# A change to a kernel

A Trainium2 kernel in raw Bass. Each change is traced through the code before it is run; then its result is given, and at the end why.

## The inputs

From the reference program:

~~~python
kernel_name = 'mk_conv_preact_d4_conv_nhwc256_r4_08f536'
~~~

The reference program's inputs, by name, type and shape:

~~~text
x: float32 [8, 16, 16, 64]
L0_conv_weight: float32 [144, 16, 16]
L0_conv_bias: float32 [16, 16]
L0_conv_gamma: float32 [16]
L0_conv_beta: float32 [16]
L0_conv_alpha: float32 [1]
L1_conv_Wq: float32 [64, 64]
L1_conv_Wk: float32 [64, 64]
L1_conv_Wv: float32 [64, 64]
L1_conv_w_lr: float32 [64]
L1_conv_w_forget: float32 [64]
L1_conv_w_eta: float32 [64]
L1_conv_w1_0: float32 [64, 128]
L1_conv_w2_0: float32 [128, 64]
L1_conv_w1_1: float32 [64, 128]
L1_conv_w2_1: float32 [128, 64]
L2_conv_W_qkv: float32 [192, 64]
L3_conv_in_w: float32 [64, 192]
L3_conv_in_b: float32 [192]
L3_conv_out_w: float32 [64, 64]
L3_conv_out_b: float32 [64]
L3_conv_gamma: float32 [64]
L3_conv_beta: float32 [64]
~~~

## The kernel

This version passes the check below. Parts that the changes do not touch are left out, as marked.

~~~python
from contextlib import ExitStack
import numpy as np
import concourse.bass as bass
from concourse import mybir
F32 = mybir.dt.float32
BF16 = mybir.dt.bfloat16
ALU = mybir.AluOpType
ACT = mybir.ActivationFunctionType
AX_X = mybir.AxisListType.X
B, H, W, C = 8, 16, 16, 64
BH, J = 2, 4
HW = H * W
POS = J * HW
NT = 2 * POS
P = 128
E1 = 128
NS = H
TOK = B * W
NK = 9
PADW = H + 6
NHD = 8
BANK = 512
GEPS = 1e-5
GC = 0.044715
GS = float(np.sqrt(2.0 / np.pi))
FILL = (1, 1, 1, 2)
UP_BANKS = ((0, 1, 3, 7), (0, 1, 2, 3))
POOL_SET = {"inv512": 1, "xpad": 2, "zero": 3, "bd": 10, "kv": 12, "scan": 16}
GRAD_SCALE = 2.0 / (W * C)
MAX_LR = 0.1
CONST_COLS = {}
def _const_layout():
    at = 0
    for name, width in (("ident", P), ("pair_half", P), ("sum16", P), ("ones64", P), ("dup64", P), ("head_sel", BH * NHD),
                        ("center_neg", C), ("center_neg_t", P), ("block_j", J), ("half_sel", 2 * P), ("tok_sel", J * P), ("gate_scale", 2),
                        ("eps", 1)):
        CONST_COLS[name] = (at, at + width)
        at += width
    return at
NCONST = _const_layout()
PARAM_COLS = {}
def _param_layout():
    at = 0
    for name, width in (("conv_bias", 2), ("conv_gamma", 2), ("conv_beta", 2), ("conv_alpha", 1), ("wk", P), ("wv", P),
                        ("wq", P), ("gates", 6), ("mats_e", 3 * C), ("w1_0", E1), ("attn_q", P),
                        ("attn_k", P), ("attn_v", P), ("scan_w", 3 * P), ("scan_b", 3), ("out_w", P), ("out_b", 1),
                        ("ln_gamma", 1), ("ln_beta", 1)):
        PARAM_COLS[name] = (at, at + width)
        at += width
    return at
NPARAM = _param_layout()
def conv_attn_scan_kernel(nc, xs_d, band_d, const_d, param_d, out_d):
    ctx = ExitStack()
    with ctx:
        def sb(name, shape):
            return ctx.enter_context(nc.sbuf_tensor(name, shape, F32))
        sems = {}
        def sem(name):
            if name not in sems:
                sems[name] = ctx.enter_context(nc.semaphore(name))
            return sems[name]
        ps = ctx.enter_context(nc.psum_tensor("ps", [P, 8, BANK], F32))
        psf = ps[:, :, :].rearrange("p b n -> p (b n)")
        const = sb("const_sb", [P, NCONST])
        param = sb("param_sb", [P, NPARAM])
        def cst(name, rows=P):
            a, b = CONST_COLS[name]
            return const[0:rows, a:b]
        def par(name):
            a, b = PARAM_COLS[name]
            return param[:, a:b]
        ident = cst("ident")
        def carve(arena):
            at = [0]
            def take(*dims):
                n = int(np.prod(dims))
                flat = arena[:, at[0]:at[0] + n]
                at[0] += n
                if len(dims) == 1:
                    return flat
                names = "abc"[:len(dims)]
                return flat.rearrange(f"p ({' '.join(names)}) -> p {' '.join(names)}", **dict(zip(names, dims)))
            return take
# ... lines 84 to 110 left out
        kbd = sb("kbd", [P, NS * TOK])
# ... lines 112 to 123 left out
        we = mem_cols(3, 8 * C)
        w10 = mem_cols(J * E1)
        wd = mem_cols(3, J * E1)
# ... lines 127 to 130 left out
        act_u = sb("act_u", [P, 2, P])
# ... lines 132 to 138 left out
        z_g = sb("z_g", [P, 2, P])
        h1bd = sb("h1bd", [P, P])
        h1mv = sb("h1mv", [P, P])
        h1_tok = sb("h1_tok", [P, P])
        spread_now = sb("spread_now", [P, J])
        k_inv = sb("k_inv", [P, 2 * J * BH])
        q_inv = sb("q_inv", [P, 2 * J * BH])
        rbd = sb("rbd", [P, P])
        dhbd = sb("dhbd", [P, P])
        dz = sb("dz", [P, 2, P])
        u_tok = sb("u_tok", [P, 2, P])
        dz_tok = sb("dz_tok", [P, 2, P])
        k_fbd = mem_cols(BANK)
        h1_fbd = mem_cols(BANK)
        r_fbd = mem_cols(BANK)
        dh_fbd = mem_cols(BANK)
        wme = sb("wme", [P, 3, C])
        wms = sb("wms", [P, 3, C])
        w11s = sb("w11s", [P, 2, C])
        w10s = sb("w10s", [P, E1])
        w10m = sb("w10m", [P, E1])
        w11m = sb("w11m", [P, E1])
# ... lines 161 to 172 left out
        ROW = W * (H + 1)
# ... lines 174 to 193 left out
        NWC = 4
        def seq_w(buf, lo, hi):
            return buf[:, :].rearrange("p (b w s) -> p b s w", w=W, s=H + 1)[:, lo:hi, 1:H + 1, :]
        def seq_b(buf, n):
            return buf[:, :].rearrange("p (w h s) -> p s h w", w=W, h=H)[:, 1 + 2 * n:3 + 2 * n]
        def seqs_b(buf, wc):
            n = W // NWC * H * (B + 1)
            return buf[:, wc * n:(wc + 1) * n]
        def bhw(ap, n=B):
            return ap.rearrange("p (b h w) -> p b h w", b=n, h=H)
        def halves(buf_cols, b2):
            return buf_cols.rearrange("p (j g w) -> p j g w", j=J, g=BH)[64 * b2:64 * b2 + 64, :, b2, :]
        def shifted(buf, n):
            dy, dx = 3 * (n // 3), 3 * (n % 3)
            return buf[:, :, dy:dy + H, dx:dx + W]
        block = ctx.enter_context(nc.Block())
        @block.sync
        def _(sp):
            sp.dma_start(xs[:, :, :], xs_d).then_inc(sem("x_in"), 16)
            sp.dma_start(const[:, :], const_d).then_inc(sem("const_in"), 16)
            sp.dma_start(band[:, :], band_d).then_inc(sem("band_in"), 16)
            sp.dma_start(param[:, :], param_d).then_inc(sem("param_in"), 16)
            for q in range(2):
                sp.wait_ge(sem("xo_ready"), q + 1)
                sp.dma_start(out_d[:, q, :, :], xo[:, q, :, :]).then_inc(sem("out_done"), 16)
            sp.wait_ge(sem("out_done"), 32)
        @block.gpsimd
        def _(pool):
            pool.memset(inv512[:, :], 1.0 / 512.0).then_inc(sem("pool_set"), 1)
            pool.memset(xpad[:, :, :, :], 0.0).then_inc(sem("pool_set"), 1)
            pool.memset(zero[:, :], 0.0).then_inc(sem("pool_set"), 1)
            pool.memset(kbd[:, :], 0.0).then_inc(sem("pool_set"), 1)
            pool.memset(vbd[:, :], 0.0).then_inc(sem("pool_set"), 1)
            pool.memset(h1bd[:, :], 0.0).then_inc(sem("pool_set"), 1)
            pool.memset(rbd[:, :], 0.0).then_inc(sem("pool_set"), 1)
            pool.memset(dhbd[:, :], 0.0).then_inc(sem("pool_set"), 1)
            pool.memset(r_fbd[:, :], 0.0).then_inc(sem("pool_set"), 1)
            pool.memset(u_tok[:, 1, :], 0.0).then_inc(sem("pool_set"), 1)
            pool.memset(kpad[:, :, :, :], 0.0).then_inc(sem("pool_set"), 1)
            pool.memset(vpad[:, :, :, :], 0.0).then_inc(sem("pool_set"), 1)
            pool.wait_ge(sem("q_inv"), 1)
            pool.tensor_copy(hf[:, :].rearrange("p (n c) -> p n c", c=C),
                             q_inv[:, :].unsqueeze(2).broadcast_to([P, 2 * J * BH, C])).then_inc(sem("q_spread"), 1)
            pool.wait_ge(sem("const_in"), 16)
            pool.wait_ge(sem("coef_ready"), 1)
            with pool.Fori(0, NS) as t:
                pool.wait_ge(sem("g10"), t + 1)
                pool.wait_ge(sem("ktok_ready"), 2)
                pool.tensor_copy(keep_now[:, 0:8], keep_e[:, bass.ts(t, 8)]).then_inc(sem("keep_now"), 1)
                pool.tensor_copy(keep_now[:, 8:12], keep_d[:, bass.ts(t, J)]).then_inc(sem("keep_now"), 1)
                pool.tensor_tensor(spread_now[:, :], cst("block_j"), lrh[:, bass.ds(t, 1)].broadcast_to([P, J]),
                                   ALU.mult).then_inc(sem("keep_now"), 1)
                pool.wait_ge(sem("keep_now"), 3 * t + 3)
                pool.wait_ge(sem("ktok_ready"), 2)
                pool.tensor_tensor(k_fbd[:, :].rearrange("p (j n) -> p j n", j=J),
                                   ktok[:, bass.ts(t, P)].unsqueeze(1).broadcast_to([P, J, P]),
                                   spread_now[:, :].unsqueeze(2).broadcast_to([P, J, P]), ALU.mult).then_inc(sem("k_fbd"), 1)
                def kept_part(m, new, done):
                    pool.wait_ge(sem(new), t + 1)
                    pool.tensor_tensor(qe[:, m, :].rearrange("p (b d) -> p b d", b=8),
                                       we[:, m, :].rearrange("p (b d) -> p b d", b=8),
                                       keep_now[:, 0:8].unsqueeze(2).broadcast_to([P, 8, C]),
                                       ALU.mult).then_inc(sem(done), 1)
                kept_part(1, "w11_new", "q_11")
                kept_part(2, "w21_new", "q_21")
                pool.wait_ge(sem("h1_ready"), t + 1)
                pool.wait_ge(sem("v_ready"), 2)
                pool.tensor_tensor(h1mv[:, :], h1bd[:, :], vbd[:, bass.ts(t, P)], ALU.subtract).then_inc(sem("h1mv"), 1)
                kept_part(0, "w20_new", "q_20")
                pool.wait_ge(sem("w10_new"), t + 1)
                pool.tensor_tensor(q10[:, :].rearrange("p (j e) -> p j e", j=J), w10[:, :].rearrange("p (j e) -> p j e", j=J),
                                   keep_now[:, 8:12].unsqueeze(2).broadcast_to([P, J, E1]),
                                   ALU.mult).then_inc(sem("q_10"), 1)
                pool.wait_ge(sem("h1_tok"), t + 1)
                pool.tensor_tensor(h1_fbd[:, :].rearrange("p (j n) -> p j n", j=J),
                                   h1_tok[:, :].unsqueeze(1).broadcast_to([P, J, P]),
                                   spread_now[:, :].unsqueeze(2).broadcast_to([P, J, P]), ALU.mult).then_inc(sem("h1_fbd"), 1)
            pool.wait_ge(sem("aq_ready"), 1)
            pool.wait_ge(sem("ak_ready"), 1)
# ... lines 273 to 295 left out
        def _(act):
# ... lines 297 to 299 left out
            act.wait_ge(sem("gvar0"), 1)
            act.activation(gst[:, 3, :], gst[:, 2, :], ACT.Sqrt, bias=cst("eps")).then_inc(sem("gstd0"), 1)
            act.wait_ge(sem("cvar"), 1)
            act.activation(csm[:, 2, :], csm[:, 1, :], ACT.Sqrt, bias=cst("eps")).then_inc(sem("cstd"), 1)
            act.wait_ge(sem("caff"), 1)
            for m in range(2):
                act.activation(relu_p[:, m, :], ps[:, m, :], ACT.Relu, bias=csm[:, 5, m:m + 1], scale=csm[:, 4, m:m + 1])
                act.activation(relu_n[:, m, :], ps[:, m, :], ACT.Relu, bias=csm[:, 7, m:m + 1],
                               scale=csm[:, 6, m:m + 1]).then_inc(sem("relu"), 1)
            act.wait_ge(sem("x1_tp"), 1)
            act.activation(xc[:, :], psf[:, 2 * BANK:4 * BANK], ACT.Copy).then_inc(sem("x1_ready"), 1)
            act.wait_ge(sem("nvar"), 1)
            act.activation(nsm[:, 2, :], nsm[:, 1, :], ACT.Sqrt, bias=cst("eps")).then_inc(sem("nstd"), 1)
            act.preload_act_table_set("gelu_apprx_tanh_and_others")
            act.wait_ge(sem("gate_done"), 1)
            act.activation(gates[:, :], psf[0:6, 0:POS], ACT.Tanh, scale=0.5).then_inc(sem("gate_sig"), 1)
            act.wait_ge(sem("kq_done"), 1)
            act.activation(sq[:, :, :], ps[:, 2:4, :], ACT.Square).then_inc(sem("kq_sq"), 1)
            act.preload_act_table_set("sqrt_and_others")
            act.activation(kraw[:, :], psf[:, 2 * BANK:4 * BANK], ACT.Copy).then_inc(sem("kraw"), 1)
            act.wait_ge(sem("kq_sum"), 1)
            act.activation(k_inv[:, :], ps[:, 6, 0:2 * J * BH], ACT.Sqrt).then_inc(sem("kq_norm"), 1)
            act.wait_ge(sem("kq_done"), 2)
            act.activation(sq[:, :, :], ps[:, 4:6, :], ACT.Square).then_inc(sem("kq_sq"), 1)
            act.activation(qraw[:, :], psf[:, 4 * BANK:6 * BANK], ACT.Copy).then_inc(sem("qraw"), 1)
            act.wait_ge(sem("kq_sum"), 2)
            act.activation(q_inv[:, :], ps[:, 6, 2 * J * BH:4 * J * BH], ACT.Sqrt).then_inc(sem("kq_norm"), 1)
            act.preload_act_table_set("gelu_apprx_tanh_and_others")
            act.wait_ge(sem("pool_set"), POOL_SET["bd"] - 2)
            act.wait_ge(sem("v_done"), 1)
            for b2 in range(BH):
                act.activation(vbd[:, :].rearrange("p (t j g w) -> p g t j w", t=NS, j=J, g=BH)[64 * b2:64 * b2 + 64, b2],
                               psf[64 * b2:64 * b2 + 64, 4 * BANK:6 * BANK].rearrange("p (j t w) -> p t j w", j=J, t=NS),
                               ACT.Copy).then_inc(sem("v_ready"), 1)
            for half, bank in ((0, 6), (1, 4)):
                act.wait_ge(sem("ktok_tp"), half + 1)
                act.activation(ktok[:, half * POS:(half + 1) * POS], psf[:, bank * BANK:(bank + 2) * BANK], ACT.Copy)\
                   .then_inc(sem("ktok_ready"), 1)
            with act.Fori(0, NS) as t:
                def hidden(i, done, ready, kept):
                    act.wait_ge(sem(done), t + 1)
                    act.activation(act_u[:, i, :], ps[:, 4, P * i:P * i + P], ACT.Gelu_apprx_tanh).then_inc(sem(ready), 1)
                    act.activation(z_sq[:, i, :], ps[:, 4, P * i:P * i + P], ACT.Square)
                    act.activation(z_cp[:, i, :], ps[:, 4, P * i:P * i + P], ACT.Copy).then_inc(sem(kept), 1)
                def tanh(i, y, th):
                    act.wait_ge(sem(y), t + 1)
                    act.activation(z_t[:, i, :], z_y[:, i, :], ACT.Tanh, scale=GS * GC).then_inc(sem(th), 1)
                def tanh_sq(i, th, t2):
                    act.wait_ge(sem(th), t + 1)
                    act.activation(z_t2[:, i, :], z_t[:, i, :], ACT.Square).then_inc(sem(t2), 1)
                def turned(m, bank, tp, cp):
                    act.wait_ge(sem(tp), t + 1)
                    act.activation(wd[:, m, :], ps[:, bank, :], ACT.Copy).then_inc(sem(cp), 1)
                def token_rows(out, bank, col, tp, done):
                    act.wait_ge(sem(tp), t + 1)
                    act.activation(out, ps[:, bank, col:col + P], ACT.Copy).then_inc(sem(done), 1)
                hidden(0, "z0_done", "u0_ready", "z0_kept")
                turned(1, 7, "w11_tp", "w11_d")
                token_rows(u_tok[:, 0, :], 7, P, "u0_tp", "u0_tok")
                tanh(0, "y0", "tanh0")
                turned(2, 6, "w21_tp", "w21_d")
                tanh_sq(0, "tanh0", "t2_0")
                hidden(1, "z1_done", "u1_ready", "z1_kept")
                turned(0, 6, "w20_tp", "w20_d")
                token_rows(h1_tok[:, :], 7, 0, "h1_tp", "h1_tok")
                tanh(1, "y1", "tanh1")
                tanh_sq(1, "tanh1", "t2_1")
                token_rows(u_tok[:, 1, :], 7, P, "u1_tp", "u1_tok")
                token_rows(dz_tok[:, 1, :], 6, 2 * P, "dz1_tp", "dz1_tok")
                token_rows(dz_tok[:, 0, :], 6, 3 * P, "dz0_tp", "dz0_tok")
            act.wait_ge(sem("wm_tp"), 1)
            act.activation(w10m[:, :], ps[:, 4, 0:E1], ACT.Copy, scale=1.0 / B).then_inc(sem("wm_ready"), 1)
            for i in range(2):
                for n in range(4):
                    act.wait_ge(sem("zf_done"), 4 * i + n + 1)
                    act.activation(uf[:, n * BANK:(n + 1) * BANK], ps[:, UP_BANKS[i][n], :], ACT.Gelu_apprx_tanh).then_inc(sem("uf_ready"), 1)
                if i == 0:
                    act.wait_ge(sem("wm_tp"), 2)
                    act.activation(w11m[:, :], ps[:, 6, 0:E1], ACT.Copy).then_inc(sem("wm_ready"), 1)
            act.wait_ge(sem("nvar"), 2)
            act.activation(nsm[:, 2, :], nsm[:, 1, :], ACT.Sqrt, bias=cst("eps")).then_inc(sem("nstd"), 1)
            act.wait_ge(sem("aqkv_done"), 1)
            act.activation(aq[:, :], psf[:, 0:2 * BANK], ACT.Copy).then_inc(sem("aq_ready"), 1)
            act.wait_ge(sem("pool_set"), POOL_SET["kv"])
            act.wait_ge(sem("aqkv_done"), 3)
            act.activation(vpad[:, :, 3:3 + H, 3:3 + W], bhw(psf[:, 4 * BANK:6 * BANK], J), ACT.Copy).then_inc(sem("av_ready"), 1)
            act.wait_ge(sem("sub_ready"), 1)
            act.activation(att[:, :, :], att[:, :, :], ACT.Exp, scale=float((C // NHD) ** -0.5)).then_inc(sem("exp_done"), 1)
            act.wait_ge(sem("att_ready"), 1)
            for n in range(NK):
                if n >= 2:
                    act.wait_ge(sem("att_tp"), n - 1)
                act.activation(attx[n % 2][:, :].rearrange("p (h d) -> p h d", d=C // NHD),
                               att[:, n, :].unsqueeze(2).broadcast_to([P, P, C // NHD]), ACT.Copy).then_inc(sem("attx_ready"), 1)
            act.wait_ge(sem("nvar"), 3)
            act.activation(nsm[:, 2, :], nsm[:, 1, :], ACT.Sqrt, bias=cst("eps")).then_inc(sem("nstd"), 1)
            act.preload_act_table_set("sigmoid_and_others")
            act.wait_ge(sem("pool_set"), POOL_SET["scan"])
# ... lines 398 to 406 left out
            for n in range(4):
# ... lines 408 to 410 left out
                act.wait_ge(sem("inp_ready"), n + 1)
                act.activation(seq_b(inp_b, n), seq_w(inp, 2 * n, 2 * n + 2), ACT.Copy).then_inc(sem("inp_b"), 1)
            act.preload_act_table_set("sqrt_and_others")
            for n in range(4):
# ... lines 415 to 417 left out
            act.wait_ge(sem("yvar"), 4)
            act.activation(yv[:, :], yv[:, :], ACT.Sqrt, scale=1.0 / C, bias=cst("eps")).then_inc(sem("ystd"), 1)
        @block.vector
        def _(dve):
            linked = [0]
            def link(ins):
                linked[0] += 1
                ins.then_inc(sem("dve_link"), 1)
                dve.wait_ge(sem("dve_link"), linked[0])
# ... lines 427 to 433 left out
            def group_cols(row):
                return gst[:, row, :].rearrange("p (b g) -> p b g", b=B).unsqueeze(3).broadcast_to([P, B, C // 2, 2])
# ... lines 436 to 491 left out
               .then_inc(sem("w10_new"), 1)
# ... lines 493 to 513 left out
            for b2 in range(BH):
                s = slice(64 * b2, 64 * b2 + 64)
                last = dve.tensor_tensor(kbd[:, :].rearrange("p (t j g w) -> p g t j w", t=NS, j=J, g=BH)[s, b2],
                                         kraw[s, :].rearrange("p (j t w) -> p t j w", j=J, t=NS),
                                         psf[s, 0:2 * BANK].rearrange("p (j t w) -> p t j w", j=J, t=NS), ALU.mult)
            last.then_inc(sem("kbd_ready"), 1)
            dve.wait_ge(sem("kq_norm"), 2)
            link(dve.tensor_scalar(q_inv[:, :], q_inv[:, :], 1e-12, None, ALU.max))
# ... lines 522 to 525 left out
            dve.wait_ge(sem("m_zero"), 3)
            dve.wait_ge(sem("g10"), 1)
            dve.wait_ge(sem("coef_ready"), 1)
            with dve.Fori(0, NS) as t:
                def mom_scale(m):
                    if m < 3:
                        v = ps[:, m, :].rearrange("p (b d) -> p b d", b=8)
                        dve.tensor_tensor(v, v, eta_e[:, bass.ts(t, 8)].unsqueeze(2).broadcast_to([P, 8, C]), ALU.mult)\
                           .then_inc(sem("scaled"), 1)
                    else:
                        v = ps[:, 3, :].rearrange("p (j e) -> p j e", j=J)
                        dve.tensor_tensor(v, v, eta_d[:, bass.ts(t, J)].unsqueeze(2).broadcast_to([P, J, E1]), ALU.mult)\
                           .then_inc(sem("scaled"), 1)
                def arg(i, kept, y):
                    dve.wait_ge(sem(kept), t + 1)
                    dve.scalar_tensor_tensor(z_y[:, i, :], z_sq[:, i, :], 1.0 / GC, z_cp[:, i, :], ALU.add, ALU.mult)\
                       .then_inc(sem(y), 1)
                def slope_1(i, t2):
                    dve.wait_ge(sem(t2), t + 1)
                    dve.scalar_tensor_tensor(z_s1[:, i, :], z_t2[:, i, :], -1.0, z_cp[:, i, :], ALU.add, ALU.mult).then_inc(sem("slope"), 1)
                def slope_2(i):
                    dve.wait_ge(sem("slope"), 6 * t + 3 * i + 1)
                    dve.scalar_tensor_tensor(z_s2[:, i, :], z_sq[:, i, :], 1.0 / (3.0 * GC), z_s1[:, i, :], ALU.add, ALU.mult)\
                       .then_inc(sem("slope"), 1)
                def slope_3(i):
                    dve.wait_ge(sem("slope"), 6 * t + 3 * i + 2)
                    dve.scalar_tensor_tensor(z_g[:, i, :], z_s2[:, i, :], -3.0 * GC * GS, z_t[:, i, :], ALU.mult, ALU.add)\
                       .then_inc(sem("slope"), 1)
                def by_pair(out, col, tp, done, scale):
                    dve.wait_ge(sem(tp), t + 1)
                    dve.scalar_tensor_tensor(out[:, :].rearrange("p (j n) -> p j n", j=J),
                                             ps[:, 7, col:col + P].unsqueeze(1).broadcast_to([P, J, P]), scale,
                                             cst("block_j").unsqueeze(2).broadcast_to([P, J, P]), ALU.mult, ALU.mult)\
                       .then_inc(sem(done), 1)
                def updated(m, grad, q, done):
                    dve.wait_ge(sem(grad), t + (1 if m < 3 else 2))
                    dve.wait_ge(sem(q), t + 1)
                    if m < 3:
                        dve.tensor_tensor(we[:, m, :], ps[:, m, :], qe[:, m, :], ALU.add).then_inc(sem(done), 1)
                    else:
                        dve.tensor_tensor(w10[:, :], ps[:, 3, :], q10[:, :], ALU.add).then_inc(sem(done), 1)
                mom_scale(1)
                updated(2, "g21", "q_21", "w21_new")
                dve.wait_ge(sem("h1_ps"), t + 1)
                for b2 in range(BH):
                    last = dve.tensor_tensor(halves(h1bd[:, :], b2), halves(ps[:, 5, 0:P], b2),
                                             halves(kbd[:, bass.ts(t, P)], b2), ALU.add)
                last.then_inc(sem("h1_ready"), 1)
                arg(0, "z0_kept", "y0")
                mom_scale(0)
                mom_scale(2)
                slope_1(0, "t2_0")
                arg(1, "z1_kept", "y1")
                slope_2(0)
                slope_3(0)
                dve.wait_ge(sem("h1mv"), t + 1)
                dve.wait_ge(sem("h2_ps"), t + 1)
                for b2 in range(BH):
                    last = dve.tensor_tensor(halves(rbd[:, :], b2), halves(ps[:, 5, P:2 * P], b2), halves(h1mv[:, :], b2), ALU.add)
                last.then_inc(sem("r_ready"), 1)
                slope_1(1, "t2_1")
                slope_2(1)
                slope_3(1)
                dve.wait_ge(sem("slope"), 6 * t + 6)
                dve.wait_ge(sem("du1_done"), t + 1)
                dve.scalar_tensor_tensor(dz[:, 1, :], z_g[:, 1, :], 1.0, ps[:, 4, 2 * P:3 * P], ALU.add, ALU.mult).then_inc(sem("dz1_ready"), 1)
                by_pair(r_fbd, 2 * P, "r_tp", "r_fbd", lrn[:, bass.ds(t, 1)])
                dve.wait_ge(sem("r_ready"), t + 1)
                dve.wait_ge(sem("dh1_ps"), t + 1)
                for b2 in range(BH):
                    last = dve.scalar_tensor_tensor(halves(dhbd[:, :], b2), halves(ps[:, 5, 2 * P:3 * P], b2), 0.5,
                                                    halves(rbd[:, :], b2), ALU.mult, ALU.add)
                last.then_inc(sem("dh1_ready"), 1)
                mom_scale(3)
                dve.wait_ge(sem("du0_done"), t + 1)
                dve.scalar_tensor_tensor(dz[:, 0, :], z_g[:, 0, :], 1.0, ps[:, 4, 3 * P:4 * P], ALU.add, ALU.mult).then_inc(sem("dz0_ready"), 1)
                by_pair(dh_fbd, 3 * P, "dh1_tp", "dh_fbd", lrn[:, bass.ds(t, 1)])
                updated(1, "g11", "q_11", "w11_new")
                updated(3, "g10", "q_10", "w10_new")
                updated(0, "g20", "q_20", "w20_new")
            dve.wait_ge(sem("w11_new"), NS + 1)
            dve.wait_ge(sem("w20_new"), NS + 1)
            link(dve.tensor_reduce(wms[:, 0:2, :], we[:, 0:2, :].rearrange("p m (b d) -> p m d b", b=8), AX_X, ALU.add))
            dve.tensor_scalar(w11s[:, :, :], wms[:, 1, :].unsqueeze(1).broadcast_to([P, 2, C]), 1.0 / B, None, ALU.mult)
            dve.tensor_scalar(wme[:, 0, :], wms[:, 0, :], 1.0 / B, None, ALU.mult).then_inc(sem("wm_sum"), 1)
            dve.wait_ge(sem("g21"), NS + 1)
            dve.wait_ge(sem("q_21"), NS + 1)
            link(dve.tensor_tensor(we[:, 2, :], ps[:, 2, :], qe[:, 2, :], ALU.add))
            link(dve.tensor_reduce(wms[:, 2, :], we[:, 2, :].rearrange("p (b d) -> p d b", b=8), AX_X, ALU.add))
            dve.tensor_scalar(wme[:, 2, :], wms[:, 2, :], 1.0 / B, None, ALU.mult).then_inc(sem("wm_sum"), 1)
            dve.wait_ge(sem("hf_done"), 1)
            dve.tensor_tensor(hf[:, :], psf[:, 4 * BANK:6 * BANK], qt[:, :], ALU.add).then_inc(sem("hf_ready"), 1)
# ... lines 618 to 621 left out
            group_norm(1)
            dve.tensor_scalar(wout[0:C, :], par("out_w")[0:C, 0:C], par("ln_gamma")[0:C], None, ALU.mult).then_inc(sem("wout"), 1)
            dve.wait_ge(sem("pool_set"), POOL_SET["kv"] - 1)
            dve.wait_ge(sem("aqkv_done"), 2)
# ... lines 626 to 628 left out
            def gate_chunk(wc):
                n = W // NWC
                dve.wait_ge(sem("og_ready"), 4)
                dve.wait_ge(sem("sum_done"), wc + 1)
                dve.tensor_tensor(bhw(tot)[:, :, :, wc * n:(wc + 1) * n],
                                  ps[:, 4 + wc, :].rearrange("p (b w h) -> p b h w", b=B, w=n),
                                  bhw(og[:, :])[:, :, :, wc * n:(wc + 1) * n], ALU.mult).then_inc(sem("tot_ready"), 1)
            def head_sums(n):
                dve.wait_ge(sem("qk_tp"), n + 1)
                dve.tensor_reduce(att[:, n, :], psf[:, (n % 2) * 2 * BANK:(n % 2 + 1) * 2 * BANK].rearrange("p (n d) -> p n d", d=C // NHD),
                                  AX_X, ALU.add).then_inc(sem("score_done"), 1)
# ... lines 640 to 715 left out
        def _(pe):
# ... lines 717 to 743 left out
            def keep_warm(bank, n):
                for _ in range(n):
                    pe.matmul(ps[:, bank, :], zero_bf[:, 0:P], zero_bf[:, :], start=True, stop=True)
            pe.wait_ge(sem("pool_set"), POOL_SET["zero"])
            keep_warm(0, 8)
            def norm_group(n):
                pe.wait_ge(sem("npart"), n + 1)
                pe.matmul(ps[:, 7, 0:2 * J], cst("pair_half"), nsm[:, 6:8, :].rearrange("p s j -> p (s j)"), start=True, stop=True)\
                  .then_inc(sem("ngroup"), 1)
# ... lines 753 to 756 left out
            def project(bank, w, src):
                for n in range(2):
                    mm = pe.matmul(ps[:, bank + n, :], w, src[:, n * BANK:(n + 1) * BANK], start=True, stop=True)
                return mm
# ... lines 761 to 765 left out
            def square_sums(col):
                for i in range(2 * J):
                    mm = pe.matmul(ps[:, 6, col + BH * i:col + BH * i + BH], sq[:, i // J, (i % J) * P:(i % J + 1) * P],
                                   cst("ones64")[:, 0:P:64], start=True, stop=True)
                return mm
            def turn_all(at, src):
                for i in range(2 * J):
                    mm = pe.transpose(psf[:, at * BANK + i * P:at * BANK + (i + 1) * P], src[:, i * P:(i + 1) * P], ident)
                return mm
# ... lines 775 to 791 left out
            pe.wait_ge(sem("kq_norm"), 1)
            square_sums(2 * J * BH).then_inc(sem("kq_sum"), 1)
            pe.wait_ge(sem("qraw"), 1)
            project(4, par("wv"), xn).then_inc(sem("v_done"), 1)
            def turn_keys(bank, half):
                for t in range(NS // 2):
                    mm = pe.transpose(psf[:, bank * BANK + t * P:bank * BANK + (t + 1) * P],
                                      kbd[:, half * POS + t * P:half * POS + (t + 1) * P], ident)
                mm.then_inc(sem("ktok_tp"), 1)
# ... lines 801 to 808 left out
            turn_keys(4, 1)
            for m in range(4):
                if m == 2:
                    pe.wait_ge(sem("qt_ready"), 1)
                pe.matmul(ps[:, m, :], zero_bf[:, 0:P], zero_bf[:, :], start=True, stop=True)\
                  .then_inc(sem("m_zero" if m < 3 else "g10"), 1)
            pe.wait_ge(sem("ktok_ready"), 2)
            pe.wait_ge(sem("pool_set"), POOL_SET["bd"])
            with pe.Fori(0, NS) as t:
                def per_pair(bank, col, w, x):
                    for j in range(J):
                        mm = pe.matmul(ps[:, bank, col + 32 * j:col + 32 * j + 32], w[:, P * j:P * j + P],
                                       x[:, 32 * j:32 * j + 32], start=True, stop=True)
                    return mm
                def turn(bank, col, x):
                    return pe.transpose(ps[:, bank, col:col + P], x, ident)
                def turn_weights(bank, m):
                    for j in range(J):
                        mm = turn(bank, P * j, we[:, m, P * j:P * j + P])
                    return mm
                def gradient(m, left, right, half):
                    cols = slice(half * BANK // 2, (half + 1) * BANK // 2)
                    return pe.matmul(ps[:, m, cols], left, right[:, cols], start=False, stop=False, skip_group_check=True)
                pe.wait_ge(sem("w10_new"), t + 1)
                for j in range(J):
                    mm = pe.matmul(ps[:, 4, 32 * j:32 * j + 32], w10[:, P * j:P * j + P], kbd[:, bass.ds(t * P + 32 * j, 32)],
                                   start=True, stop=True)
                mm.then_inc(sem("z0_done"), 1)
                gradient(2, u_tok[:, 1, :], r_fbd, 1).then_inc(sem("g21"), 1)
                pe.wait_ge(sem("w11_new"), t + 1)
                turn_weights(7, 1).then_inc(sem("w11_tp"), 1)
                pe.wait_ge(sem("w20_new"), t + 1)
                pe.wait_ge(sem("u0_ready"), t + 1)
                per_pair(5, 0, we[:, 0, :], act_u[:, 0, :]).then_inc(sem("h1_ps"), 1)
                pe.wait_ge(sem("w21_new"), t + 1)
                turn_weights(6, 2).then_inc(sem("w21_tp"), 1)
                pe.wait_ge(sem("w11_d"), t + 1)
                turn(7, P, act_u[:, 0, :]).then_inc(sem("u0_tp"), 1)
                pe.wait_ge(sem("z0_kept"), t + 1)
                keep_warm(4, FILL[0])
                pe.wait_ge(sem("h1_ready"), t + 1)
                per_pair(4, P, wd[:, 1, :], h1bd).then_inc(sem("z1_done"), 1)
                pe.wait_ge(sem("u0_tok"), t + 1)
                turn(7, 0, h1bd[:, :]).then_inc(sem("h1_tp"), 1)
                pe.wait_ge(sem("w21_d"), t + 1)
                turn_weights(6, 0).then_inc(sem("w20_tp"), 1)
                keep_warm(5, FILL[1])
                pe.wait_ge(sem("u1_ready"), t + 1)
                per_pair(5, P, we[:, 2, :], act_u[:, 1, :]).then_inc(sem("h2_ps"), 1)
                pe.wait_ge(sem("h1_tok"), t + 1)
                turn(7, P, act_u[:, 1, :]).then_inc(sem("u1_tp"), 1)
                pe.wait_ge(sem("z1_kept"), t + 1)
                keep_warm(4, FILL[2])
                pe.wait_ge(sem("r_ready"), t + 1)
                per_pair(4, 2 * P, wd[:, 2, :], rbd).then_inc(sem("du1_done"), 1)
                pe.wait_ge(sem("u1_tok"), t + 1)
                turn(7, 2 * P, rbd[:, :]).then_inc(sem("r_tp"), 1)
                keep_warm(5, FILL[3])
                pe.wait_ge(sem("dz1_ready"), t + 1)
                per_pair(5, 2 * P, we[:, 1, :], dz[:, 1, :]).then_inc(sem("dh1_ps"), 1)
                pe.wait_ge(sem("w20_d"), t + 1)
                turn(6, 2 * P, dz[:, 1, :]).then_inc(sem("dz1_tp"), 1)
                pe.wait_ge(sem("scaled"), 4 * t + 3)
                pe.wait_ge(sem("r_fbd"), t + 1)
                gradient(2, u_tok[:, 1, :], r_fbd, 0)
                pe.wait_ge(sem("dh1_ready"), t + 1)
                per_pair(4, 3 * P, wd[:, 0, :], dhbd).then_inc(sem("du0_done"), 1)
                turn(7, 3 * P, dhbd[:, :]).then_inc(sem("dh1_tp"), 1)
                pe.wait_ge(sem("dz1_tok"), t + 1)
                pe.wait_ge(sem("scaled"), 4 * t + 1)
                pe.wait_ge(sem("h1_fbd"), t + 1)
                gradient(1, dz_tok[:, 1, :], h1_fbd, 0)
                pe.wait_ge(sem("dz0_ready"), t + 1)
                turn(6, 3 * P, dz[:, 0, :]).then_inc(sem("dz0_tp"), 1)
                gradient(1, dz_tok[:, 1, :], h1_fbd, 1).then_inc(sem("g11"), 1)
                pe.wait_ge(sem("scaled"), 4 * t + 4)
                pe.wait_ge(sem("k_fbd"), t + 1)
                pe.wait_ge(sem("dz0_tok"), t + 1)
                for j in range(J):
                    mm = pe.matmul(ps[:, 3, P * j:P * j + P], k_fbd[:, P * j:P * j + P], dz_tok[:, 0, :], start=False, stop=False,
                                   skip_group_check=True)
                mm.then_inc(sem("g10"), 1)
                pe.wait_ge(sem("scaled"), 4 * t + 2)
                pe.wait_ge(sem("dh_fbd"), t + 1)
                gradient(0, u_tok[:, 0, :], dh_fbd, 0)
                gradient(0, u_tok[:, 0, :], dh_fbd, 1).then_inc(sem("g20"), 1)
            pe.matmul(ps[:, 2, BANK // 2:], u_tok[:, 1, :], r_fbd[:, BANK // 2:], start=False, stop=False,
                      skip_group_check=True).then_inc(sem("g21"), 1)
            pe.wait_ge(sem("w10_new"), NS + 1)
            for j in range(J):
                mm = pe.matmul(ps[:, 4, 0:E1], cst("dup64"), w10[:, j * E1:(j + 1) * E1], start=(j == 0), stop=(j == J - 1))
            mm.then_inc(sem("wm_tp"), 1)
            keep_warm(5, 4)
            pe.wait_ge(sem("wm_ready"), 1)
            def up(w, src, i):
                for n in range(4):
                    bh, half = n // 2, n % 2
                    if i:
                        pe.wait_ge(sem("uf_ready"), 4 * i)
                    pe.matmul(ps[:, UP_BANKS[i][n], :], w[64 * bh:64 * bh + 64, :], src[64 * bh:64 * bh + 64, half * BANK:(half + 1) * BANK],
                              start=True, stop=True).then_inc(sem("zf_done"), 1)
            def down(w, bank, i):
                for n in range(4):
                    bh, half = n // 2, n % 2
                    pe.wait_ge(sem("uf_ready"), 4 * i + n + 1)
                    mm = pe.matmul(ps[64 * bh:64 * bh + 64, bank + half, :], w, uf[:, n * BANK:(n + 1) * BANK], start=True, stop=True)
                mm.then_inc(sem("hf_done"), 1)
            pe.wait_ge(sem("w11_new"), NS + 1)
            pe.wait_ge(sem("w20_new"), NS + 1)
            up(w10m, qt, 0)
            pe.wait_ge(sem("wm_sum"), 1)
            pe.transpose(ps[:, 6, 0:E1], w11s[:, :, :].rearrange("p g d -> p (g d)"), ident).then_inc(sem("wm_tp"), 1)
            down(wme[:, 0, :], 4, 0)
            pe.wait_ge(sem("wm_sum"), 2)
# ... lines 923 to 942 left out
            def turn_att(n):
                if n >= 2:
                    pe.wait_ge(sem("pv_ready"), n - 1)
                a0 = (2 if n % 2 else 0) * BANK
                pe.wait_ge(sem("attx_ready"), n + 1)
                for i in range(8):
                    mm = pe.transpose(psf[:, a0 + i * P:a0 + (i + 1) * P], attx[n % 2][:, i * P:(i + 1) * P], ident)
                mm.then_inc(sem("att_tp"), 1)
# ... lines 951 to 978 left out
            pe.wait_ge(sem("xn_ready"), 3 * J)
            def feature(f, n, bank):
                bh, half = n // 2, n % 2
                pe.matmul(ps[:, bank, :], par("scan_w")[64 * bh:64 * bh + 64, f * P:(f + 1) * P],
                          xn[64 * bh:64 * bh + 64, half * BANK:(half + 1) * BANK], start=True, stop=True).then_inc(sem("feat_done"), 1)
            for n in range(4):
                feature(0, n, n)
# ... lines 986 to 994 left out
            for wc in range(NWC):
# ... lines 996 to 999 left out
                pe.matmul(ps[:, 4 + wc, :], ident, seqs_b(fb, wc).rearrange("p (n s) -> p s n", s=B + 1)[:, 1:, :],
                          start=False, stop=True).then_inc(sem("sum_done"), 1)
            pe.wait_ge(sem("og_ready"), 4)
            pe.wait_ge(sem("tot_ready"), NWC)
# ... lines 1004 to 1006 left out
                mm.then_inc(sem("out_mm"), 1)
def _constants():
    c = np.zeros((P, NCONST), np.float32)
    def put(name, value):
        a, b = CONST_COLS[name]
        v = np.asarray(value, np.float32).reshape(-1, b - a)
        c[:v.shape[0], a:b] = v
    i = np.arange(P)
    put("ident", np.eye(P))
    put("pair_half", 0.5 * (i[:, None] // 2 == i[None] // 2))
    put("sum16", (i[:, None] // 16 == i[None] // 16) / 16.0)
    put("ones64", i[:, None] // 64 == i[None] // 64)
    put("dup64", i[:, None] % 64 == i[None] % 64)
    put("head_sel", i[:, None] // 8 == np.arange(BH * NHD)[None])
    ch = 2 * (i // 4) + i % 2
    center_neg = 1.0 / C - (ch[:, None] == np.arange(C)[None])
    put("center_neg", center_neg)
    put("center_neg_t", center_neg.T)
    put("block_j", i[:, None] // 32 == np.arange(J)[None])
    half = np.zeros((6, 2, BH, 64), np.float32)
    tok = np.zeros((6, J, J, BH, W), np.float32)
    for b2 in range(BH):
# ... lines 1029 to 1038 left out
def _block_diag(m):
    out = np.zeros((2 * m.shape[0], 2 * m.shape[1]), np.float32)
    out[:m.shape[0], :m.shape[1]] = m
    out[m.shape[0]:, m.shape[1]:] = m
    return out
def kernel(x, L0_conv_weight, L0_conv_bias, L0_conv_gamma, L0_conv_beta, L0_conv_alpha, L1_conv_Wq, L1_conv_Wk, L1_conv_Wv,
# ... lines 1045 to 1056 left out
    def put(name, value):
        a, b = PARAM_COLS[name]
        blk[:, a:b] = np.asarray(value).reshape(P, b - a)
    def rows16(v):
        return np.repeat(np.asarray(v).reshape(2, 8), 16, axis=1).T
    def twice(m):
        return np.concatenate([np.asarray(m)] * 2, axis=0)
    put("conv_bias", np.asarray(L0_conv_bias).reshape(2, P).T)
# ... lines 1065 to 1087 left out
    args = [nc.dram_tensor(n, a.shape, F32, kind="ExternalInput").ap() for n, a in arrays.items()]
    out = nc.dram_tensor("out", (P, 2, J, P), F32, kind="ExternalOutput").ap()
# ... lines 1090 to 1094 left out
~~~

## The check

Each version is built for the chip and then run in the instruction-level simulator with its race detector on. The run must end, and the outputs must be finite and agree with the reference within bounds. A version can fail by a data race, a semaphore race, a deadlock, NaN or inf, wrong values, a read of memory that it has not written, or a refusal by the build. The simulator fills memory that was never written with NaN and refuses most reads of bytes that still belong to an earlier tile.

## Change 1, to the kernel above

~~~diff
--- before.py
+++ after.py
@@ -23,7 +23,7 @@
 GEPS = 1e-5
 GC = 0.044715
 GS = float(np.sqrt(2.0 / np.pi))
-FILL = (1, 1, 1, 2)
+FILL = (0, 1, 1, 1)
 UP_BANKS = ((0, 1, 3, 7), (0, 1, 2, 3))
 POOL_SET = {"inv512": 1, "xpad": 2, "zero": 3, "bd": 10, "kv": 12, "scan": 16}
 GRAD_SCALE = 2.0 / (W * C)
@@ -31,7 +31,7 @@
 CONST_COLS = {}
 def _const_layout():
     at = 0
-    for name, width in (("ident", P), ("pair_half", P), ("sum16", P), ("ones64", P), ("dup64", P), ("head_sel", BH * NHD),
+    for name, width in (("ident", P), ("twice", P), ("own_half", P), ("pair_half", P), ("sum16", P), ("ones64", P), ("dup64", P), ("head_sel", BH * NHD),
                         ("center_neg", C), ("center_neg_t", P), ("block_j", J), ("half_sel", 2 * P), ("tok_sel", J * P), ("gate_scale", 2),
                         ("eps", 1)):
         CONST_COLS[name] = (at, at + width)
@@ -145,9 +145,10 @@
         q_inv = sb("q_inv", [P, 2 * J * BH])
         rbd = sb("rbd", [P, P])
         dhbd = sb("dhbd", [P, P])
-        dz = sb("dz", [P, 2, P])
+        dz1 = sb("dz1", [P, P])
         u_tok = sb("u_tok", [P, 2, P])
         dz_tok = sb("dz_tok", [P, 2, P])
+        g_tok = sb("g_tok", [P, P])
         k_fbd = mem_cols(BANK)
         h1_fbd = mem_cols(BANK)
         r_fbd = mem_cols(BANK)
@@ -255,11 +256,11 @@
                                        keep_now[:, 0:8].unsqueeze(2).broadcast_to([P, 8, C]),
                                        ALU.mult).then_inc(sem(done), 1)
                 kept_part(1, "w11_new", "q_11")
-                kept_part(2, "w21_new", "q_21")
+                kept_part(0, "w20_new", "q_20")
                 pool.wait_ge(sem("h1_ready"), t + 1)
                 pool.wait_ge(sem("v_ready"), 2)
                 pool.tensor_tensor(h1mv[:, :], h1bd[:, :], vbd[:, bass.ts(t, P)], ALU.subtract).then_inc(sem("h1mv"), 1)
-                kept_part(0, "w20_new", "q_20")
+                kept_part(2, "w21_new", "q_21")
                 pool.wait_ge(sem("w10_new"), t + 1)
                 pool.tensor_tensor(q10[:, :].rearrange("p (j e) -> p j e", j=J), w10[:, :].rearrange("p (j e) -> p j e", j=J),
                                    keep_now[:, 8:12].unsqueeze(2).broadcast_to([P, J, E1]),
@@ -357,16 +358,16 @@
                 turned(1, 7, "w11_tp", "w11_d")
                 token_rows(u_tok[:, 0, :], 7, P, "u0_tp", "u0_tok")
                 tanh(0, "y0", "tanh0")
-                turned(2, 6, "w21_tp", "w21_d")
                 tanh_sq(0, "tanh0", "t2_0")
                 hidden(1, "z1_done", "u1_ready", "z1_kept")
-                turned(0, 6, "w20_tp", "w20_d")
+                turned(2, 6, "w21_tp", "w21_d")
                 token_rows(h1_tok[:, :], 7, 0, "h1_tp", "h1_tok")
                 tanh(1, "y1", "tanh1")
                 tanh_sq(1, "tanh1", "t2_1")
                 token_rows(u_tok[:, 1, :], 7, P, "u1_tp", "u1_tok")
+                turned(0, 6, "w20_tp", "w20_d")
                 token_rows(dz_tok[:, 1, :], 6, 2 * P, "dz1_tp", "dz1_tok")
-                token_rows(dz_tok[:, 0, :], 6, 3 * P, "dz0_tp", "dz0_tok")
+                token_rows(g_tok[:, :], 6, 3 * P, "g0_tp", "g0_tok")
             act.wait_ge(sem("wm_tp"), 1)
             act.activation(w10m[:, :], ps[:, 4, 0:E1], ACT.Copy, scale=1.0 / B).then_inc(sem("wm_ready"), 1)
             for i in range(2):
@@ -565,43 +566,36 @@
                     else:
                         dve.tensor_tensor(w10[:, :], ps[:, 3, :], q10[:, :], ALU.add).then_inc(sem(done), 1)
                 mom_scale(1)
+                dve.wait_ge(sem("h1_ps"), t + 1)
+                dve.tensor_tensor(h1bd[:, :], ps[:, 5, 0:P], cst("own_half"), ALU.mult).then_inc(sem("h1_ready"), 1)
+                arg(0, "z0_kept", "y0")
                 updated(2, "g21", "q_21", "w21_new")
-                dve.wait_ge(sem("h1_ps"), t + 1)
-                for b2 in range(BH):
-                    last = dve.tensor_tensor(halves(h1bd[:, :], b2), halves(ps[:, 5, 0:P], b2),
-                                             halves(kbd[:, bass.ts(t, P)], b2), ALU.add)
-                last.then_inc(sem("h1_ready"), 1)
-                arg(0, "z0_kept", "y0")
-                mom_scale(0)
                 mom_scale(2)
                 slope_1(0, "t2_0")
                 arg(1, "z1_kept", "y1")
                 slope_2(0)
                 slope_3(0)
-                dve.wait_ge(sem("h1mv"), t + 1)
                 dve.wait_ge(sem("h2_ps"), t + 1)
-                for b2 in range(BH):
-                    last = dve.tensor_tensor(halves(rbd[:, :], b2), halves(ps[:, 5, P:2 * P], b2), halves(h1mv[:, :], b2), ALU.add)
-                last.then_inc(sem("r_ready"), 1)
+                dve.tensor_tensor(rbd[:, :], ps[:, 5, P:2 * P], cst("own_half"), ALU.mult).then_inc(sem("r_ready"), 1)
                 slope_1(1, "t2_1")
                 slope_2(1)
                 slope_3(1)
                 dve.wait_ge(sem("slope"), 6 * t + 6)
                 dve.wait_ge(sem("du1_done"), t + 1)
-                dve.scalar_tensor_tensor(dz[:, 1, :], z_g[:, 1, :], 1.0, ps[:, 4, 2 * P:3 * P], ALU.add, ALU.mult).then_inc(sem("dz1_ready"), 1)
+                dve.scalar_tensor_tensor(dz1[:, :], z_g[:, 1, :], 1.0, ps[:, 4, 2 * P:3 * P], ALU.add, ALU.mult).then_inc(sem("dz1_ready"), 1)
                 by_pair(r_fbd, 2 * P, "r_tp", "r_fbd", lrn[:, bass.ds(t, 1)])
-                dve.wait_ge(sem("r_ready"), t + 1)
                 dve.wait_ge(sem("dh1_ps"), t + 1)
-                for b2 in range(BH):
-                    last = dve.scalar_tensor_tensor(halves(dhbd[:, :], b2), halves(ps[:, 5, 2 * P:3 * P], b2), 0.5,
-                                                    halves(rbd[:, :], b2), ALU.mult, ALU.add)
-                last.then_inc(sem("dh1_ready"), 1)
+                dve.scalar_tensor_tensor(dhbd[:, :], ps[:, 5, 2 * P:3 * P], 0.5, cst("own_half"), ALU.mult, ALU.mult)\
+                   .then_inc(sem("dh1_ready"), 1)
                 mom_scale(3)
+                mom_scale(0)
+                dve.wait_ge(sem("g0_tok"), t + 1)
                 dve.wait_ge(sem("du0_done"), t + 1)
-                dve.scalar_tensor_tensor(dz[:, 0, :], z_g[:, 0, :], 1.0, ps[:, 4, 3 * P:4 * P], ALU.add, ALU.mult).then_inc(sem("dz0_ready"), 1)
+                dve.scalar_tensor_tensor(dz_tok[:, 0, :], g_tok[:, :], 1.0, ps[:, 4, 3 * P:4 * P], ALU.add, ALU.mult)\
+                   .then_inc(sem("dz0_ready"), 1)
                 by_pair(dh_fbd, 3 * P, "dh1_tp", "dh_fbd", lrn[:, bass.ds(t, 1)])
+                updated(3, "g10", "q_10", "w10_new")
                 updated(1, "g11", "q_11", "w11_new")
-                updated(3, "g10", "q_10", "w10_new")
                 updated(0, "g20", "q_20", "w20_new")
             dve.wait_ge(sem("w11_new"), NS + 1)
             dve.wait_ge(sem("w20_new"), NS + 1)
@@ -815,11 +809,13 @@
             pe.wait_ge(sem("ktok_ready"), 2)
             pe.wait_ge(sem("pool_set"), POOL_SET["bd"])
             with pe.Fori(0, NS) as t:
-                def per_pair(bank, col, w, x):
+                def per_pair(bank, col, w, x, start=True):
                     for j in range(J):
                         mm = pe.matmul(ps[:, bank, col + 32 * j:col + 32 * j + 32], w[:, P * j:P * j + P],
-                                       x[:, 32 * j:32 * j + 32], start=True, stop=True)
+                                       x[:, 32 * j:32 * j + 32], start=start, stop=True, skip_group_check=not start)
                     return mm
+                def begin(col, scale, x):
+                    pe.matmul(ps[:, 5, col:col + P], cst(scale), x, start=True, stop=False, skip_group_check=True)
                 def turn(bank, col, x):
                     return pe.transpose(ps[:, bank, col:col + P], x, ident)
                 def turn_weights(bank, m):
@@ -834,29 +830,32 @@
                     mm = pe.matmul(ps[:, 4, 32 * j:32 * j + 32], w10[:, P * j:P * j + P], kbd[:, bass.ds(t * P + 32 * j, 32)],
                                    start=True, stop=True)
                 mm.then_inc(sem("z0_done"), 1)
-                gradient(2, u_tok[:, 1, :], r_fbd, 1).then_inc(sem("g21"), 1)
+                keep_warm(5, FILL[0])
                 pe.wait_ge(sem("w11_new"), t + 1)
                 turn_weights(7, 1).then_inc(sem("w11_tp"), 1)
+                begin(0, "ident", kbd[:, bass.ts(t, P)])
                 pe.wait_ge(sem("w20_new"), t + 1)
                 pe.wait_ge(sem("u0_ready"), t + 1)
-                per_pair(5, 0, we[:, 0, :], act_u[:, 0, :]).then_inc(sem("h1_ps"), 1)
-                pe.wait_ge(sem("w21_new"), t + 1)
-                turn_weights(6, 2).then_inc(sem("w21_tp"), 1)
+                per_pair(5, 0, we[:, 0, :], act_u[:, 0, :], start=False).then_inc(sem("h1_ps"), 1)
+                gradient(2, u_tok[:, 1, :], r_fbd, 1).then_inc(sem("g21"), 1)
                 pe.wait_ge(sem("w11_d"), t + 1)
                 turn(7, P, act_u[:, 0, :]).then_inc(sem("u0_tp"), 1)
                 pe.wait_ge(sem("z0_kept"), t + 1)
-                keep_warm(4, FILL[0])
+                keep_warm(4, FILL[1])
                 pe.wait_ge(sem("h1_ready"), t + 1)
                 per_pair(4, P, wd[:, 1, :], h1bd).then_inc(sem("z1_done"), 1)
                 pe.wait_ge(sem("u0_tok"), t + 1)
                 turn(7, 0, h1bd[:, :]).then_inc(sem("h1_tp"), 1)
+                pe.wait_ge(sem("w21_new"), t + 1)
+                turn_weights(6, 2).then_inc(sem("w21_tp"), 1)
+                pe.wait_ge(sem("h1mv"), t + 1)
+                begin(P, "ident", h1mv[:, :])
+                pe.wait_ge(sem("u1_ready"), t + 1)
+                per_pair(5, P, we[:, 2, :], act_u[:, 1, :], start=False).then_inc(sem("h2_ps"), 1)
+                pe.wait_ge(sem("h1_tok"), t + 1)
+                turn(7, P, act_u[:, 1, :]).then_inc(sem("u1_tp"), 1)
                 pe.wait_ge(sem("w21_d"), t + 1)
                 turn_weights(6, 0).then_inc(sem("w20_tp"), 1)
-                keep_warm(5, FILL[1])
-                pe.wait_ge(sem("u1_ready"), t + 1)
-                per_pair(5, P, we[:, 2, :], act_u[:, 1, :]).then_inc(sem("h2_ps"), 1)
-                pe.wait_ge(sem("h1_tok"), t + 1)
-                turn(7, P, act_u[:, 1, :]).then_inc(sem("u1_tp"), 1)
                 pe.wait_ge(sem("z1_kept"), t + 1)
                 keep_warm(4, FILL[2])
                 pe.wait_ge(sem("r_ready"), t + 1)
@@ -864,31 +863,33 @@
                 pe.wait_ge(sem("u1_tok"), t + 1)
                 turn(7, 2 * P, rbd[:, :]).then_inc(sem("r_tp"), 1)
                 keep_warm(5, FILL[3])
+                begin(2 * P, "twice", rbd[:, :])
                 pe.wait_ge(sem("dz1_ready"), t + 1)
-                per_pair(5, 2 * P, we[:, 1, :], dz[:, 1, :]).then_inc(sem("dh1_ps"), 1)
+                per_pair(5, 2 * P, we[:, 1, :], dz1, start=False).then_inc(sem("dh1_ps"), 1)
                 pe.wait_ge(sem("w20_d"), t + 1)
-                turn(6, 2 * P, dz[:, 1, :]).then_inc(sem("dz1_tp"), 1)
-                pe.wait_ge(sem("scaled"), 4 * t + 3)
+                turn(6, 2 * P, dz1[:, :]).then_inc(sem("dz1_tp"), 1)
+                turn(6, 3 * P, z_g[:, 0, :]).then_inc(sem("g0_tp"), 1)
+                pe.wait_ge(sem("scaled"), 4 * t + 2)
                 pe.wait_ge(sem("r_fbd"), t + 1)
                 gradient(2, u_tok[:, 1, :], r_fbd, 0)
                 pe.wait_ge(sem("dh1_ready"), t + 1)
-                per_pair(4, 3 * P, wd[:, 0, :], dhbd).then_inc(sem("du0_done"), 1)
+                for j in range(J):
+                    mm = pe.matmul(ps[32 * j:32 * j + 32, 4, 3 * P:4 * P], dhbd[:, 32 * j:32 * j + 32], wd[:, 0, P * j:P * j + P],
+                                   start=True, stop=True)
+                mm.then_inc(sem("du0_done"), 1)
                 turn(7, 3 * P, dhbd[:, :]).then_inc(sem("dh1_tp"), 1)
                 pe.wait_ge(sem("dz1_tok"), t + 1)
-                pe.wait_ge(sem("scaled"), 4 * t + 1)
                 pe.wait_ge(sem("h1_fbd"), t + 1)
                 gradient(1, dz_tok[:, 1, :], h1_fbd, 0)
+                pe.wait_ge(sem("scaled"), 4 * t + 3)
+                pe.wait_ge(sem("k_fbd"), t + 1)
                 pe.wait_ge(sem("dz0_ready"), t + 1)
-                turn(6, 3 * P, dz[:, 0, :]).then_inc(sem("dz0_tp"), 1)
-                gradient(1, dz_tok[:, 1, :], h1_fbd, 1).then_inc(sem("g11"), 1)
-                pe.wait_ge(sem("scaled"), 4 * t + 4)
-                pe.wait_ge(sem("k_fbd"), t + 1)
-                pe.wait_ge(sem("dz0_tok"), t + 1)
                 for j in range(J):
                     mm = pe.matmul(ps[:, 3, P * j:P * j + P], k_fbd[:, P * j:P * j + P], dz_tok[:, 0, :], start=False, stop=False,
                                    skip_group_check=True)
                 mm.then_inc(sem("g10"), 1)
-                pe.wait_ge(sem("scaled"), 4 * t + 2)
+                gradient(1, dz_tok[:, 1, :], h1_fbd, 1).then_inc(sem("g11"), 1)
+                pe.wait_ge(sem("scaled"), 4 * t + 4)
                 pe.wait_ge(sem("dh_fbd"), t + 1)
                 gradient(0, u_tok[:, 0, :], dh_fbd, 0)
                 gradient(0, u_tok[:, 0, :], dh_fbd, 1).then_inc(sem("g20"), 1)
@@ -1013,6 +1014,8 @@
         c[:v.shape[0], a:b] = v
     i = np.arange(P)
     put("ident", np.eye(P))
+    put("twice", 2 * np.eye(P))
+    put("own_half", i[:, None] // 64 == i[None] // W % BH)
     put("pair_half", 0.5 * (i[:, None] // 2 == i[None] // 2))
     put("sum16", (i[:, None] // 16 == i[None] // 16) / 16.0)
     put("ones64", i[:, None] // 64 == i[None] // 64)
~~~

### Trace

1. The diff, in order.
 - `FILL` becomes `(0, 1, 1, 1)`.
 - The constants `twice` and `own_half` add 256 columns.
 - `dz` splits into `dz1`, with a new `g_tok`.
 - Pool swaps `kept_part(2)` and `kept_part(0)`.
 - ACT moves both bank-6 `turned` calls and copies bank 6 columns 3P:4P into `g_tok` on `g0_tp`.
 - DVE replaces the half-wise adds with masked full-tile products, moves `updated(2)` and `mom_scale(0)`, writes `dz_tok[:, 0, :]` itself, and puts `updated(3)` before `updated(1)`.
 - PE gains `begin`, accumulating `per_pair`, a `z_g` transpose into bank 6 and a du0 with tokens on partitions. It also moves gradient 2 half 1, `turn_weights(6, ...)` and gradient 1 half 1, and renumbers the `scaled` waits.

2. Constants. Does `own_half` match the old halves? The old `halves` wrote partitions 64*b2.. at columns with g = b2, where g = (column // 16) % 2. `i[:, None] // 64 == i[None] // W % BH` is that mask. The `put` calls fill both new names. The block grows by 1 KiB per partition and `dz1` plus `g_tok` equal the old `dz`; no SBUF total can be formed.

3. Is the Bank 5 algebra kept?
 - `begin(0, "ident", kbd[...])` starts columns 0:P, and four matmuls with start=False add to them. No other bank-5 matmul comes between, so the has_written bits stay set. The masked sum equals the old h1.
 - `begin(P, ...)` clears the bank's bits, but only after the wait on `h1_ready`, when h1 has been consumed. Its h1mv operand is guarded by `h1mv`.
 - `begin(2 * P, "twice", rbd)` gives 2r + g, and times 0.5 that is r + 0.5g, the old formula. It follows `r_ready`, so DVE has finished reading bank 5.
 - In trip t+1, `begin(0)` follows `w11_new`, which DVE signals after its dhbd read. This closes.

4. Does the transposed du0 hold?
 - `dhbd[:, 32j:32j+32]` as the stationary operand and `wd[:, 0, Pj:Pj+P]` as the moving one give [32, 128] at partitions 32j. That is the transpose of the old result.
 - Offsets 0, 32, 64 and 96 are legal column tiles by the Trainium skill's TensorE page.
 - Nothing else in bank 4 is accumulating.
 - `dz_tok[:, 0, :]` = (g_tok + 1) × du0, with tokens on both sides, matches the transpose of the old dz0.
 - z0 of the next trip waits for `w10_new`, which comes after this DVE read of bank 4.

5. Do the `scaled` counts match? The new DVE order per trip is mom 1, 2, 3, 0, giving 4t+1 to 4t+4.
 - Trip 0: gradient 2 half 0 waits for 2, bank 3 for 3, gradient 0 for 4. Gradient 1 is covered by the wait for 2.
 - Trip 8: 34, 35, 36. Trip 15: 62, 63, 64. All agree.

6. Can the moved pieces deadlock?
 - `updated(2)` in trip 0 needs g21 >= 1 from PE (after `h1_ps`) and q_21 >= 1. The final waits for NS+1 against NS loop increments imply an initial q_21 of 1; that line is left out.
 - Pool's `kept_part(2)` needs w21_new 1, set by that update, and makes q_21 2 for trip 1. In trip 15 it makes 17 = NS+1.
 - PE's wait on `h1mv` needs only `h1_ready` and the earlier Pool parts 1 and 0.
 - ACT runs hidden 1, then w21, then h1_tok. PE issues z1, h1_tp and w21_tp before it waits for h1_tok.
 - DVE's wait for `g0_tok` depends on a transpose issued before du0. No cycle appears.

7. Are the rewritten buffers safe?
 - Gradient 1 half 1 now runs after g10, so g10 no longer covers the last read of `h1_fbd`. Pool's next write comes after its wait on `w11_new`, which follows g11, so that closes.
 - `z_g[:, 0, :]` is ready at `dz1_ready`, since DVE waited for slope 6t+6. It is not rewritten before `g0_tok`.
 - `g_tok` is overwritten only after the next trip's g0_tp, past DVE's read.

8. Bank 6 remains. PE's new lines are `turn(6, 2 * P, dz1[:, :]).then_inc(sem("dz1_tp"), 1)` and at once `turn(6, 3 * P, z_g[:, 0, :]).then_inc(sem("g0_tp"), 1)`. ACT runs `token_rows(dz_tok[:, 1, :], 6, 2 * P, "dz1_tp", "dz1_tok")`, which waits for dz1_tp >= t+1 and reads bank 6. Does anything hold the second transpose until that read is over?

9. In trip 0, PE passes `w20_d` >= 1, so ACT's earlier bank-6 copy is finished. The first transpose sets dz1_tp to 1 and releases ACT to read columns 256:384. PE's next instruction writes columns 384:512 of the same bank on all 128 partitions. Its first later wait is `scaled`, and `dz1_tok` is awaited only after the dhbd transpose. ACT does not wait for g0_tp until its following copy. Neither access is ordered before the other.

10. Do the disjoint columns excuse it? Each partition's bank is 2 KiB, or 512 fp32, so both ranges lie in bank 6. The Trainium skill's PSUM page says a TensorE write and a ScalarE read of one bank and quadrant collide even at disjoint columns, and that guarding must go by bank. Removed code had `pe.wait_ge(sem("dz1_tok"), t + 1)` before the `turn(6, 3 * P, dz[:, 0, :])`. That order is gone. Trips 8 and 15 repeat the pattern with values 9 and 16.

11. Do other neighbours in shared banks show the same? In bank 7, the u0, h1 and u1 transposes wait for `u0_tok`, `h1_tok` and `u1_tok`, and the dhbd transpose follows `dh1_ready`, issued after DVE's r_fbd read. In bank 6, the two weight turns are separated by `w21_d`, and the next trip's first one follows `g0_tok` through `dz0_ready`. Only the pair in step 9 is open.

12. The arithmetic, counts and waits otherwise hold. The forecast is a PSUM bank conflict on bank 6 in the first trip, between the z_g transpose and ACT's copy of the dz1 transpose. Unordered accesses are present on every schedule, whereas actual overlap depends on timing.

Verdict before the run: it fails with a data race (chance of passing: 9 in 100).

### Result

The version failed with a data race.

~~~text
PsumBankConflict: PSUM bank conflict (core 0): Activation READ(ps) and the earlier PE WRITE(ps) both use PSUM bank 6, partitions 0-31, and nothing orders them: the earlier instruction is PE instruction #159 and engine Activation is only synchronized with PE instructions through #158.
Prior Instruction I-1030 :  PE Matmult out=[dt.float32@ps_set+3456:[[4096, 128], [1, 128]]] in=[dt.float32@const_sb_set:[[1879, 128], [1, 128]], dt.float32@z_g_set:[[256, 128], [1, 128]]] start_tensor_calc=True stop_tensor_calc=True is_transpose=True tile_size=(128, 128) tile_position=(0, 0)  update:S[g0_tp]++1
Current Instruction I-251 : ACT Activation wait:S[dz1_tp]>=R[Activation_tmp_220] out=[dt.float32@dz_tok_set+128:[[256, 128], [1, 128]]] in=[dt.float32@ps_set+3328:[[4096, 128], [1, 128]], 0, 1, 0] func=ActivationFunctionType.Copy  update:S[dz1_tok]++1
~~~

## Trying a fix

Step 9 found this: PE #159 is the `g0_tp` transpose writing bank 6 from 3456; `dz1_tp` covers PE only through #158 while Activation reads at 3328. While both use bank 6, a repair must order write and read. Transposing `z_g` first needs no added wait and puts both writes before that read.

~~~diff
--- before.py
+++ after.py
@@ -868,6 +868,6 @@
                 per_pair(5, 2 * P, we[:, 1, :], dz1, start=False).then_inc(sem("dh1_ps"), 1)
                 pe.wait_ge(sem("w20_d"), t + 1)
+                turn(6, 3 * P, z_g[:, 0, :]).then_inc(sem("g0_tp"), 1)
                 turn(6, 2 * P, dz1[:, :]).then_inc(sem("dz1_tp"), 1)
-                turn(6, 3 * P, z_g[:, 0, :]).then_inc(sem("g0_tp"), 1)
                 pe.wait_ge(sem("scaled"), 4 * t + 2)
                 pe.wait_ge(sem("r_fbd"), t + 1)
~~~

`w20_d` clears the earlier bank 6 read, and `dz1_ready` covers both operands. With the swap, `dz1_tp` follows both transposes, so either ACT copy starts after both writes. The next bank 6 write follows `g0_tok` through `dz0_ready`. Counts and space stay unchanged, and no cycle arises. The remaining risk is a second fault that this early stop hid, in the reordered updates, the bank 5 accumulation or left-out lines. Chance of passing: 85 in 100.

The patched version passed the check.

The run confirms that the swap removes the conflict and that no second fault showed in the simulator; the patched version was not run on a chip. The patch cures the fault: `dz1_tp` now follows both writes. It gives up the chance for the first ACT copy to start before the `z_g` transpose. Placing the `z_g` transpose after PE's existing wait on `dz1_tok` would also order the two accesses; that form was not run.

## Why change 1 failed

The deciding rule comes from the message and agrees with the Trainium skill's PSUM page: order engines by bank and quadrant, not by address. Before the change, PE waited for `dz1_tok` ahead of its second bank-6 turn, so ACT's read was over before that write.

A run on a chip could go wrong if the two overlap: that page says such a pair raises `PSUM_COLLISION` and colliding reads mostly return wrong data.

The trace in hindsight. The forecast was right, and steps 8 to 10 decided it. The `dz1_tok` wait that step 10 places in removed code is still in the diff as an unchanged line; the second bank-6 transpose was moved ahead of it, so the order is gone as the step says. Recounted: `scaled` values 34 to 36 in trip 8 and 62 to 64 in trip 15, and the 256 added constant columns, hold. Step 11 is false in one detail: the u0 transpose into bank 7 waits for `w11_d`, and the h1, u1 and r transposes are the ones that wait for `u0_tok`, `h1_tok` and `u1_tok`. Bank 7 is ordered all the same, so its conclusion stands. In step 6 the word "only" is too strong: Pool's `h1mv` product also waits for `v_ready`, which ACT signals before its loop, so no cycle comes from it. Step 6 rested on left-out lines for the initial q_21; the patched version, which changes only the order of the two transposes, ran to its end and so settles that no deadlock arises there. Its pass also bears out, for the simulator, the bank-5 accumulation of step 3 and the transposed du0 of step 4.

To carry over. When a second PE write follows one whose semaphore already releases another engine's read, compare PSUM banks and quadrants rather than columns. If the second write and the read share a bank and a quadrant, either the release must follow both writes, or the second write must be ordered after the read.
